# A change to a kernel

A Trainium2 kernel in raw Bass. Each change is traced through the code before it is run; then its result is given, and at the end why.

## The inputs

From the reference program:

~~~python
kernel_name = 'mk_flamingo_gated_d4_seqx_r8_8317c4'
~~~

The reference program's inputs, by name, type and shape:

~~~text
x: float32 [4, 256, 128]
ctx_1024: float32 [4, 256, 128]
mask_1x1xSxS2_ik1: int32 [1, 1, 256, 256]
g_xattn: float32 [4]
g_ffn: float32 [4]
L0_xattn_wq: float32 [128, 128]
L0_xattn_wk: float32 [128, 128]
L0_xattn_wv: float32 [128, 128]
L0_xattn_wo: float32 [128, 128]
L0_ffn_classifier_weight: float32 [40, 128]
L0_ffn_e_score_correction_bias: float32 [40]
L0_ffn_gate_up_proj: float32 [40, 128, 128]
L0_ffn_down_proj: float32 [32, 128, 64]
L1_xattn_Wq: float32 [128, 128]
L1_xattn_bq: float32 [128]
L1_xattn_Wk: float32 [128, 128]
L1_xattn_bk: float32 [128]
L1_xattn_Wv: float32 [128, 128]
L1_xattn_bv: float32 [128]
L1_xattn_Wo: float32 [128, 128]
L1_xattn_bo: float32 [128]
L1_ffn_gate_w: float32 [16, 128]
L1_ffn_w_gate_up: float32 [16, 128, 128]
L1_ffn_w_down: float32 [16, 64, 128]
L1_ffn_shared_w_gate: float32 [352, 128]
L1_ffn_shared_w_up: float32 [352, 128]
L1_ffn_shared_w_down: float32 [128, 352]
L1_ffn_shared_gate_w: float32 [1, 128]
L2_xattn_w_q: float32 [128, 128]
L2_xattn_w_kv: float32 [128, 16]
L2_xattn_w_o: float32 [128, 128]
L2_ffn_ws1: float32 [128, 128]
L2_ffn_bs1: float32 [128]
L2_ffn_ws2: float32 [128, 128]
L2_ffn_bs2: float32 [128]
L2_ffn_We1: float32 [31, 128, 128]
L2_ffn_Be1: float32 [31, 128]
L2_ffn_We2: float32 [31, 128, 128]
L2_ffn_Be2: float32 [31, 128]
L2_ffn_Wr: float32 [128, 31]
L2_ffn_br: float32 [31]
L3_xattn_wq: float32 [128, 128]
L3_xattn_bq: float32 [128]
L3_xattn_wk: float32 [128, 128]
L3_xattn_bk: float32 [128]
L3_xattn_wv: float32 [128, 128]
L3_xattn_bv: float32 [128]
L3_xattn_wo: float32 [128, 128]
L3_xattn_bo: float32 [128]
L3_ffn_Wg: float32 [128, 8]
L3_ffn_W1: float32 [8, 128, 256]
L3_ffn_b1: float32 [8, 256]
L3_ffn_W2: float32 [8, 256, 128]
L3_ffn_b2: float32 [8, 128]
~~~

## The kernel

This version passes the check below. Parts that the changes do not touch are left out, as marked.

~~~python
from contextlib import ExitStack
import numpy as np
import concourse.bass as bass
from concourse import mybir
B, S, D, H, HD = 4, 256, 128, 16, 8
N = B * S
P = 128
NT = N // P
TB = S // P
NHALF, HALF = 2, 512
HGRP = 4
KSLOTS = 3
# ... lines 13 to 33 left out
NW, WQ, WK = 4, S // 4, S // 2
WSTART = (0, 32, 96, 128)
def even(L):
    return ROUTE[L]["E"] + ROUTE[L]["E"] % 2
def build(nc, t, out):
# ... lines 39 to 41 left out
    with ctx:
# ... lines 43 to 47 left out
        xn = sb("xn", [P, NT, D])
        xhi, xlo = sb("xhi", [P, N], f32r), sb("xlo", [P, N], f32r)
# ... lines 50 to 55 left out
        ident = consts[:, C_ID:C_ID + P]
# ... lines 57 to 60 left out
        gtan = sb("gtan", [P, 8])
# ... lines 62 to 111 left out
        onrm = xn
        onT = qf
# ... lines 114 to 152 left out
        PS = ctx.enter_context(nc.psum_tensor("PS", [P, 8, HALF], f32))
# ... lines 154 to 163 left out
        ln_var, ln_rstd, ln_xn, ln_tr, ln_xhi = sem("ln_var"), sem("ln_rstd"), sem("ln_xn"), sem("ln_tr"), sem("ln_xhi")
        ln_xlo, wq_split = sem("ln_xlo"), sem("wq_split")
# ... lines 166 to 170 left out
        kz_set, kz_flag, kz_in = sem("kz_set"), sem("kz_flag"), [sem(f"kz_in{b}") for b in range(B)]
        ac = {n: sem("ac_" + n) for n in ("kin", "kine", "kfreq", "kfe", "qin", "qine", "qfreq", "prod", "corr", "top",
# ... lines 173 to 179 stand in the diff
        emask_in, nmstep = sem("emask_in"), sem("nmstep")
        at_nmd = [sem(f"at_nmd{g}") for g in range(4)]
        rt = {n: sem("rt_" + n) for n in ("logits", "shift", "exp", "tab", "tr", "hi", "lo")}
# ... lines 183 to 192 left out
        before = [[sum(len(range(k, ROUTE[M]["ENT"], RING)) for M in range(L)) for k in range(RING)] for L in range(4)]
        UP_AHEAD = 2
        BY_PE = 2
        LOADED = {True: (0, 1), False: (0, 1)}
# ... lines 197 to 200 left out
        LAG = 10
        NU = B * H
# ... lines 203 to 206 left out
        KV_MIX, KV_LN, KV_V2 = 2, 7, 6
        k_before = [sum(c[0] == "k" for c in chunks[:n]) for n in range(len(chunks) + 1)]
        keys_done = {1: 2, 3: 9, 2: 11}
        kz_full = {1: [64] * B, 2: [128] + [0] * (B - 1), 3: [192] + [128] * (B - 1)}
        def in_window(b, n):
            return slice(b * S + WSTART[n], b * S + WSTART[n] + WK)
# ... lines 213 to 228 stand in the diff
            return 6 + kept % 2 if glu else 4 + kept
        @block.sync
        def _(sp):
# ... lines 232 to 262 left out
            def shift_windows():
# ... lines 264 to 266 left out
                for n in (1, 2):
                    first = P - WSTART[n]
# ... lines 269 to 288 left out
            def load_ring(L, w, cols):
                M = mo[L]
                n = ROUTE[L]["ENT"]
                halves = LOADED[L < 2]
# ... lines 293 to 347 left out
            def attention(L):
                A, pre = at, earlier(L)
                for G in range(4 * B):
                    b, a = divmod(G, 4)
                    sp.wait_ge(A["nmc"], pre["nmc"] + G + 1)
                    for part in range(2):
                        rows = slice(SROWS + part, P, 32)
                        dst = qwin[rows, G, :] if L == 2 else qst[rows, a, b * S:(b + 1) * S]
                        sp.dma_start(dst.bitcast(f32), nmT[part * HGRP:(part + 1) * HGRP, a, :]).then_inc(at_nmd[a], 16)
# ... lines 357 to 374 left out
        def _(pool):
            pool.memset(zerob[:, :], 0.0).then_inc(set_pool, 1)
            pool.memset(mhalf[:, :], -0.5).then_inc(set_pool, 1)
            pool.memset(ones_col[:, :], 1.0).then_inc(set_pool, 1)
# ... lines 379 to 387 stand in the diff
                ups = 2 * P if glu else P
                def split(step, slot, pair, c, ready):
                    w = ring[:, slot, c]
                    ones = ones_col[:, :].broadcast_to([P, c.stop - c.start])
                    pool.tensor_tensor(wpair[:, pair, 0, c], w, ones, ALU.mult).then_inc(M["wstep"], 1)
                    pool.wait_ge(M["wstep"], step)
                    pool.tensor_tensor(wpair[:, pair, 1, c], ring[:, slot, c], wpair[:, pair, 0, c].bitcast(f32),
                                       ALU.subtract).then_inc(ready, 1)
# ... lines 396 to 404 left out
                def add_tokens(i):
                    pool.tensor_scalar(xn[:, i, :], xn[:, i, :], gzero[:, i:i + 1], None, ALU.mult).then_inc(topped, 1)
                    pool.wait_ge(topped, 2 * i + 1)
                    pool.tensor_tensor(x[:, i, :], x[:, i, :], xn[:, i, :], ALU.add).then_inc(topped, 1)
                hidden_part(0, 0, 16 * (before[L][0] + 1), first=True)
                for e in range(RING):
# ... lines 411 to 413 left out
                    if e == 0:
                        layer_norm(2 * L + 1)
                        pool.wait_ge(rt["tab"], L + 1)
# ... lines 417 to 423 left out
                for e in range(RING * groups(n), n):
# ... lines 425 to 428 left out
                    if L == 0:
                        first = RING - 1 + 2 * (e - RING * groups(n))
# ... lines 431 to 443 left out
            def split_maxima(L):
                for G in range(4 * B):
                    b, g = divmod(G, 4)
                    done = 4 * B * (L - 1) + G
                    nm, part = negmax[:, b, :, 4 * g:4 * g + 4], nmpart[:, G, :, :, :]
# ... lines 449 to 455 left out
                    pool.tensor_tensor(part[:, :, 1, :], nm, part[:, :, 0, :].bitcast(f32),
                                       ALU.subtract).then_inc(at["nmp"], 1)
                    pool.wait_ge(at["nmp"], done + 1)
            def output_bias(L):
# ... lines 460 to 464 left out
                pool.tensor_scalar(bo[L][:, :], bo[L][:, :], gtan[:, L:L + 1], None, ALU.mult).then_inc(biased, 1)
                pool.wait_ge(biased, n + 1)
                pool.wait_ge(ln_xn, NT * (2 * L + 1))
                pool.tensor_tensor(x[:, :, :], x[:, :, :], bo[L][:, :].unsqueeze(1).broadcast_to([P, NT, D]),
                                   ALU.add).then_inc(biased, 1)
# ... lines 470 to 484 left out
        def _(pe):
# ... lines 486 to 499 stand in the diff
                o = PS[:, key_bank(n), :]
# ... lines 501 to 536 left out
            def autocorrelation():
# ... lines 538 to 594 left out
                for b in range(B):
                    mm = pe.matmul(PS[:, 4 + b // 2, (b % 2) * S:(b % 2 + 1) * S], mixo[:, b * P:(b + 1) * P],
                                   vo[:, b * S:(b + 1) * S], start=True, stop=True)
                    if b % 2 == 1:
# ... lines 599 to 612 stand in the diff
            def turn_rows(L):
                pe.wait_ge(rt["tab"], L + 1)
                for i in range(NT):
                    mm = pe.transpose(PS[0:EP, row_bank(L, i // 4), (i % 4) * P:(i % 4 + 1) * P], wtab[:, i, :], ident)
                    if i % 4 == 3:
                        mm.then_inc(rt["tr"], 1)
            def turn_back(L, hf):
                pe.wait_ge(y_out, NHALF * L + hf + 1)
# ... lines 621 to 739 left out
            def attention(L):
# ... lines 741 to 749 left out
                                           start=(k == 0), stop=(k == TB - 1))
                    mm.then_inc(A["u"], 1)
# ... lines 752 to 758 stand in the diff
                        pe.wait_ge(A["qe"], pre["qe"] + (a + 3 if L == 2 else a + 4))
                    pe.matmul(PS[:, bank, :], w[:, 0, :], xhi[:, c], start=True, stop=False)
                    pe.matmul(PS[:, bank, :], w[:, 0, :], xlo[:, c], start=False, stop=False)
                    mm = pe.matmul(PS[:, bank, :], w[:, 1, :], xhi[:, c], start=False, stop=(L == 2))
# ... lines 763 to 798 left out
                def window_maxima(v):
                    G, pair = divmod(v, 2)
# ... lines 801 to 812 left out
                def window_scores(w):
                    G, pair = divmod(w, 2)
# ... lines 815 to 848 left out
                def shifted_scores(w):
# ... lines 850 to 862 left out
                    mm.then_inc(A["st"], 1)
                def weigh_values(b, g):
# ... lines 865 to 870 left out
                    for k in range(TB):
                        for j in range(4):
                            h = 4 * g + j
                            v = 9 * ((TB * b + k) * H + h)
                            mm = pe.matmul(PS[32 * j:32 * j + 32, 4 + g // 2, (g % 2) * S:(g % 2 + 1) * S],
                                           vflat[L][:, v:v + 32], pT[:, (H * b + h) % 8, k * S:(k + 1) * S],
                                           start=(k == 0), stop=(k == TB - 1), skip_group_check=True)
                    mm.then_inc(A["pv"], 1)
                def turn_outputs(b, q, pair):
                    bank = 6 if b == B - 1 and q == 1 else 7
                    if q == 0 and pair == 0:
                        pe.wait_ge(A["oe"], pre["oe"] + b + 1)
                    if bank == 6:
                        pe.wait_ge(A["nmc"], pre["nmc"] + 4 * B)
                    elif pair == 0 and b + q > 0:
                        pe.wait_ge(A["on"], pre["on"] + TB * b + q)
                    elif pair == 0:
                        pe.wait_ge(A["qe"], pre["qe"] + adds["qe"])
                    for g in (2 * pair, 2 * pair + 1):
# ... lines 890 to 909 stand in the diff
                    for p in range(NU + LAG):
                        if p < NU:
# ... lines 912 to 914 left out
                        if p == 2:
                            if L == 3:
                                pe.wait_ge(A["ue"], B)
                            layer_norm(2 * L, (1,))
                        if p in Q_AT:
                            project_queries(1, Q_AT.index(p), 7)
                        w = p - LAG
                        if w >= 0:
# ... lines 923 to 939 stand in the diff
                            window_maxima(p)
                        if p in (2, 3, 5, 6):
# ... lines 942 to 957 left out
                    keep_busy(3, 4)
                    for pair in range(2):
                        turn_outputs(B - 2, 1, pair)
                (window_loop if L == 2 else loop)()
# ... lines 962 to 980 stand in the diff
            layer_norm(1, (0,))
            window_tiles(0)
            route(0, 0)
            layer_norm(1, (1,))
            window_tiles(1)
            route(0, 1)
# ... lines 987 to 1002 stand in the diff
                act.wait_ge(kv_mm, n + 1)
                act.activation(key_hi[L][:, hf * HALF:(hf + 1) * HALF], PS[0:rows, key_bank(n), :], ACT.Identity,
# ... lines 1005 to 1011 left out
            def values(n):
                kind, L, hf = chunks[n]
                act.wait_ge(kv_mm, n + 1)
                if L == 2:
                    act.activation(vall[2][:, :, 0, 0:HD].rearrange("p (b n) d -> p b n d", n=NW)[:, :, 0:NW:NW - 1, :],
                                   PS[:, 6 + n % 2, 0:NT * HD].rearrange("p (b t d) -> p b t d", b=B, d=HD),
                                   ACT.Copy).then_inc(kv_out, 1)
                else:
                    act.activation(vall[L][:, 4 * hf:4 * hf + 4, :, 0:HD],
                                   PS[:, 6 + n % 2, :].rearrange("p (t h d) -> p t h d", t=4, h=H),
                                   ACT.Copy).then_inc(kv_out, 1)
            def spread_picks():
                act.activation(pick.rearrange("k (e f) -> k e f", e=2 * BY_PE),
                               consts[0:2 * EP, C_ID3:C_ID3 + 2 * BY_PE].unsqueeze(2).broadcast_to([2 * EP, 2 * BY_PE, P // 2]),
                               ACT.Copy).then_inc(astep, 1)
            def route(L):
                SM = ROUTE[L]["SM"]
                act.wait_ge(rt["shift"], L + 1)
                act.activation(probs[:, :, 0:SM], shifted[:, :, 0:SM], ACT.Exp).then_inc(rt["exp"], 1)
                if L == 1:
                    act.activation(zsg[:, :], picked[:, :, 16], ACT.Exp, scale=-1.0).then_inc(rt["exp"], 1)
                func = ACT.Silu if L < 2 else (ACT.Gelu if L == 2 else ACT.Relu)
                act.activation(warm[:, :], gates[:, 0:1], func).then_inc(astep, 1)
            def experts(L, glu):
# ... lines 1036 to 1085 left out
                act.activation(yT[:, 0:HALF], PS[:, 0, :], ACT.Copy, scale=gtan[:, 4 + L:5 + L]).then_inc(y_out, 1)
                act.wait_ge(M["y"], UP_AHEAD + 2 * n)
                act.activation(yT[:, HALF:N], PS[:, 1, :], ACT.Copy, scale=gtan[:, 4 + L:5 + L]).then_inc(y_out, 1)
            def attention(L):
                A, sc = at, SCALE[L]
                pre = earlier(L)
                def take_masked(b):
                    act.wait_ge(A["u"], b + 1)
                    act.activation(umask[:, b, :, :], PS[:, U_BANK[b], 0:TB * H * 9].rearrange("p (q n) -> p q n", q=TB),
                                   ACT.Copy).then_inc(A["ue"], 1)
# ... lines 1096 to 1099 left out
                def copy_max(G):
                    b, g = divmod(G, 4)
                    act.wait_ge(A["nmt"], pre["nmt"] + G + 1)
                    if L > 1 or b > 0:
                        act.wait_ge(at_nmd[g], 32 * (B * (L - 1) + b))
# ... lines 1105 to 1110 stand in the diff
                        act.wait_ge(A["ot"], pre["ot"] + TB * b)
                    o = oT[:, :]
                    if L == 2:
                        o = o.rearrange("p (a n q) -> p n a q", a=TB * HGRP, n=NW)
                    act.activation(o, banks(4), ACT.Copy).then_inc(A["oe"], 1)
# ... lines 1116 to 1127 left out
                def loop():
                    copy_max(0)
                    for w in range(NU):
                        if w % 4 == 0 and (w + 4) // 4 < 4 * B:
                            copy_max((w + 4) // 4)
                        if w + LAG in Q_AT:
# ... lines 1134 to 1143 stand in the diff
                        if a % 2 == 1:
                            copy_max(a // 2)
                    copy_max(2)
                    for w in range(NUW):
                        if w % 2 == 0 and w // 2 + 3 < 4 * B:
                            copy_max(w // 2 + 3)
# ... lines 1150 to 1157 stand in the diff
                    if w >= 8:
                        act.wait_ge(A["pv"], pre["pv"] + (w - 8) // 4 + 1)
# ... lines 1160 to 1168 stand in the diff
                    for n in (KV_LN + 2, KV_LN + 3):
                        key_low(n)
            def zero_keys(first, last):
                blocks = kz[:, 1:KSLOTS, :, :].rearrange("p s h n -> p (s h n)").rearrange("p (c a n) -> p c a n", a=2, n=HALF)
                for c in range(first, last):
                    act.activation(blocks[:, c, :, :], zerob[:, :].unsqueeze(1).broadcast_to([P, 2, HALF]),
                                   ACT.Copy).then_inc(kz_set, 1)
# ... lines 1176 to 1182 left out
            act.activation(gtan[:, :], gates[:, :], ACT.Tanh).then_inc(gate_ready, 1)
            act.wait_ge(ac["kin"], 1)
            act.activation(dft_k[:, 0:HALF], PS[:, 0, :], ACT.Copy).then_inc(ac["kine"], 1)
            zero_keys(4, 6)
            act.wait_ge(ac["qin"], 1)
            act.activation(dft_q[:, 0:HALF], PS[:, 2, :], ACT.Copy).then_inc(ac["qine"], 1)
            zero_keys(6, 8)
            for f in range(2):
                act.wait_ge(ac["kfreq"], f + 1)
                act.activation(kfreq[:, f, :], PS[:, 4 + f, :], ACT.Copy).then_inc(ac["kfe"], 1)
            act.wait_ge(ac["z"], 1)
            act.activation(vo[:, :], banks(4), ACT.Copy).then_inc(ac["ze"], 1)
# ... lines 1195 to 1200 left out
            act.activation(vo[:, :], banks(4), ACT.Copy).then_inc(ac["voe"], 1)
# ... lines 1202 to 1204 left out
            act.activation(mixo, PS[:, 0, :], ACT.Copy).then_inc(ac["moe"], 1)
# ... lines 1206 to 1208 left out
            layer_norm(1)
            values(KV_V2)
            spread_picks()
            route(0)
            experts(0, True)
            for L in range(1, 4):
                attention(L)
                layer_norm(2 * L + 1, (1,))
                route(L)
                experts(L, L < 2)
        @block.vector
        def _(dve):
            steps = [0]
            def link(ins):
                steps[0] += 1
                ins.then_inc(dstep, 1)
                dve.wait_ge(dstep, steps[0])
            def run(instructions):
                for n, ins in enumerate(instructions):
# ... lines 1228 to 1249 stand in the diff
                        add(hf)
                    if hf == 0:
                        ln_statistics(s, 0)
                if s > 0:
                    ln_apply(s, 0)
                    ln_statistics(s, 1)
                    ln_turned(s, (0,))
                    ln_apply(s, 1)
                    if s == 1:
                        ln_turned(s, (1,))
                    return
# ... lines 1261 to 1274 stand in the diff
                run(dve.tensor_copy(wrpair[L][:, 0:E[L]], wr[L][:, :]) for L in range(4))
                run(dve.tensor_tensor(wrpair[L][:, E[L]:2 * E[L]], wr[L][:, :], wrpair[L][:, 0:E[L]].bitcast(f32),
                                      ALU.subtract) for L in range(4))
            def autocorrelation():
# ... lines 1279 to 1282 left out
                dve.tensor_copy(identb[:, :], ident).then_inc(set_dve, 1)
                dve.tensor_scalar(minus[:, :], ident, -1.0, None, ALU.mult).then_inc(set_dve, 1)
                dve.wait_ge(ac["kin"], 2)
                dve.tensor_copy(dft_k[:, HALF:N], PS[:, 1, :]).then_inc(ac["kine"], 1)
# ... lines 1287 to 1289 left out
                dve.tensor_scalar(brow[0:2, :], brow_in, consts[0:2, C_SGN + 2:C_SGN + 3], None, ALU.mult).then_inc(bias_rows, 1)
                dve.wait_ge(bias_rows, 1)
                dve.scalar_tensor_tensor(out=brow[0:2, :], in0=brow_in, scalar=consts[0:2, C_SGN + 3:C_SGN + 4],
                                         in1=brow[0:2, :].bitcast(f32), op0=ALU.mult, op1=ALU.add).then_inc(bias_rows, 1)
                dve.wait_ge(ac["qin"], 2)
                dve.tensor_copy(dft_q[:, HALF:N], PS[:, 3, :]).then_inc(ac["qine"], 1)
                dve.wait_ge(bias_rows, 2)
                prepare_routing()
                for n, (qx, kx) in enumerate(((0, 0), (0, 1), (1, 1), (1, 0))):
                    dve.wait_ge(ac["kfe"], kx + 1)
                    dve.wait_ge(ac["qfreq"], qx + 1)
                    dve.tensor_tensor(prod[:, (0, 3, 1, 2)[n], :], PS[:, 6 + qx, :], kfreq[:, kx, :], ALU.mult).then_inc(ac["prod"], 1)
                dve.wait_ge(ac["prod"], 4)
                dve.tensor_tensor(prod[:, 4, :], prod[:, 2, :], prod[:, 3, :], ALU.subtract).then_inc(ac["prod"], 1)
                dve.tensor_copy(eye[:, :], ident).then_inc(set_dve, 1)
                for L in (2, 3):
                    dve.tensor_copy(b2pair[L][:, 0, :], b2[L]).then_inc(set_dve, 1)
                    dve.wait_ge(set_dve, 2 * L)
                    dve.tensor_tensor(b2pair[L][:, 1, :], b2[L], b2pair[L][:, 0, :].bitcast(f32),
                                      ALU.subtract).then_inc(set_dve, 1)
# ... lines 1310 to 1317 left out
                dve.tensor_tensor(w0, top, corr8[:, :, 0:1].broadcast_to([P, B, TOPLAGS]), ALU.subtract).then_inc(ac["top"], 1)
# ... lines 1319 to 1331 left out
                dve.tensor_tensor(mixT.rearrange("p b (h r) -> p b h r", h=H),
                                  mix8[:, :, :].unsqueeze(2).broadcast_to([P, B, H, HD]),
                                  consts[:, C_BLK:C_BLK + H].unsqueeze(1).unsqueeze(3).broadcast_to([P, B, H, HD]),
                                  ALU.mult).then_inc(ac["mix"], 1)
                dve.wait_ge(gate_ready, 1)
            def route(L):
                r = ROUTE[L]
                E, SM, K = r["E"], r["SM"], r["K"]
# ... lines 1340 to 1346 stand in the diff
                link(dve.tensor_copy(raw, lg[:, :, :, even(L):even(L) + E]))
                link(dve.tensor_tensor(raw, lg[:, :, :, 0:E], raw, ALU.add))
                if L == 2:
                    link(dve.tensor_tensor(scores[:, :, 0:E], scores[:, :, 0:E],
                                           br2[:, :].unsqueeze(1).broadcast_to([P, NT, E]), ALU.add))
                if L == 0:
                    link(dve.tensor_reduce(rmax[:, :], shifted[:, :, 0:SM], AX.X, ALU.max))
                    dve.tensor_tensor(shifted[:, :, 0:SM], shifted[:, :, 0:SM],
                                      rmax[:, :].unsqueeze(2).broadcast_to([P, NT, SM]), ALU.subtract).then_inc(rt["shift"], 1)
                    dve.wait_ge(rt["exp"], 1)
# ... lines 1357 to 1364 left out
                if L > 0:
                    dve.tensor_tensor(shifted[:, :, 0:SM], scores[:, :, 0:SM], top8[:, :, 0:1].broadcast_to([P, NT, SM]),
                                      ALU.subtract).then_inc(rt["shift"], 1)
# ... lines 1368 to 1370 left out
                if L > 0:
                    dve.wait_ge(rt["exp"], L + 2)
# ... lines 1373 to 1402 left out
            def experts(L, glu):
# ... lines 1404 to 1456 left out
                if L == 3:
                    for hf in range(NHALF):
                        dve.wait_ge(y_turned, NHALF * L + hf + 1)
                        xs = x[:, 4 * hf:4 * hf + 4, :].rearrange("p a n -> p (a n)")
                        dve.tensor_tensor(xs, PS[:, 2 + hf, :], xs, ALU.add).then_inc(x_done, 1)
# ... lines 1462 to 1477 left out
            def attention(L):
                A, pre = at, earlier(L)
                def finish_queries(hf, a, bank):
                    dst = queries(L, hf, a)
                    dve.wait_ge(A["qt"], pre["qt"] + HGRP * hf + a + 1)
                    dve.scalar_tensor_tensor(out=dst, in0=PS[:, bank, :], scalar=consts[:, C_SGN + 1:C_SGN + 2],
                                             in1=dst.bitcast(f32), op0=ALU.mult, op1=ALU.add).then_inc(A["qe"], 1)
                for a in range(HGRP if L == 2 else 1):
                    finish_queries(0, a, 2 + a)
                if L == 2:
                    ln_turned(4, (1,))
                def normalise(b, q):
                    dve.wait_ge(A["ot"], pre["ot"] + TB * b + q + 1)
                    o = PS[:, 6 if b == B - 1 and q == 1 else 7, :].rearrange("p (h c) -> p h c", h=H)[:, :, 0:9]
                    if L == 3:
                        dve.wait_ge(A["em"], b + 1)
                        link(dve.tensor_tensor(ocor[:, q, :, :], umask[:, b, q, :].rearrange("p (h c) -> p h c", h=H),
                                               emask[:, b, q, :].unsqueeze(2).broadcast_to([P, H, 9]), ALU.mult))
                        link(dve.tensor_tensor(ocomb[:, q, :, :], o, ocor[:, q, :, :], ALU.add))
                        o = ocomb[:, q, :, :]
                    link(dve.reciprocal(orec[:, q, :], o[:, :, 8]))
                    dve.tensor_tensor(onrm[:, TB * b + q, :].rearrange("p (h d) -> p h d", h=H), o[:, :, 0:HD],
                                      orec[:, q, :].unsqueeze(2).broadcast_to([P, H, HD]), ALU.mult).then_inc(A["on"], 1)
                for v in range(NUW if L == 2 else 0):
                    G, pair = divmod(v, 2)
                    b, n = divmod(G, NW)
                    dve.wait_ge(A["s"], pre["s"] + v + 1)
                    dve.tensor_reduce(negmax[:, b, pair, HGRP * n:HGRP * (n + 1)],
                                      PS[:, v % 2, :].rearrange("p (j k) -> p j k", j=HGRP), AX.X, ALU.max,
                                      negate=True).then_inc(A["mx"], 1)
# ... lines 1508 to 1515 left out
                for v in range(0 if L == 2 else NU):
                    b, h = divmod(v, H)
                    dve.wait_ge(A["s"], pre["s"] + v + 1)
                    if L == 1:
                        dve.tensor_reduce(negmax[:, b, :, h], PS[:, v % 2, :].rearrange("p (q k) -> p q k", q=TB),
                                          AX.X, ALU.max, negate=True).then_inc(A["mx"], 1)
                    else:
                        if v >= 2:
                            dve.wait_ge(A["mx"], pre["mx"] + v - 1)
# ... lines 1525 to 1528 left out
                        ins.then_inc(A["mx"], 1)
                    if L == 3 and h % HGRP == HGRP - 1:
                        dve.wait_ge(A["mx"], pre["mx"] + v + 1)
# ... lines 1532 to 1537 left out
                    if v == 9:
                        ln_turned(2 * L, (1,))
                    if v - 2 in Q_AT:
                        finish_queries(1, Q_AT.index(v - 2), 7)
                    if v >= LAG + H and (v - LAG) % H in (7, 11):
# ... lines 1543 to 1560 stand in the diff
            experts(0, True)
            for L in range(1, 4):
# ... lines 1563 to 1591 left out
def band_windows():
    part, own = np.divmod(np.arange(WQ), 32)
    out = []
    for n, first in enumerate(WSTART):
# ... lines 1596 to 1611 left out
def arrays(i):
# ... lines 1613 to 1626 left out
    for L, (wq, wk, wv, wo) in att.items():
# ... lines 1628 to 1636 left out
    for L in range(4):
# ... lines 1638 to 1640 left out
    def glu(gate, up, down):
        pair = lambda w: w.reshape(-1, P, D)
# ... lines 1643 to 1675 left out
~~~

## The check

Each version is built for the chip and then run in the instruction-level simulator with its race detector on. The run must end, and the outputs must be finite and agree with the reference within bounds. A version can fail by a data race, a semaphore race, a deadlock, NaN or inf, wrong values, a read of memory that it has not written, or a refusal by the build. The simulator fills memory that was never written with NaN and refuses most reads of bytes that still belong to an earlier tile. The race detector takes semaphore waits and drains, with what follows from them, as order. Queue order serves between TensorE's matmuls and transposes, except in the row-tile case below; on another engine it does not order a compute instruction's write after an earlier compute instruction's read, whatever the distance. It also counts as data races, when nothing orders them, two engines on one PSUM bank and 32-partition quadrant, reads included; two matmuls from different row tiles of one tiling mode into one bank and quadrant; and two Pool instructions in which different Q7 cores both read or both write the same 16 partitions, the cores being counted from each operand's start partition. A wait on an engine's compute instruction covers its earlier compute instructions. Most reads of SBUF or PSUM bytes last written under another tensor's name are refused, padding included.

## Change 1, to the kernel above

~~~diff
--- before.py
+++ after.py
@@ -173,7 +173,8 @@
                                           "exp", "mix", "mo", "moe", "z", "ze", "vo", "voe", "out")}
         adds = dict(q=8, qt=8, qe=8, s=B * H, mx=B * H, nmp=4 * B, nmt=4 * B, nmc=4 * B,
                     st=B * H, p=B * H, pv=4 * B, oe=B, ot=TB * B, on=TB * B, fin_t=2, fin_e=2, fin=2)
-        adds_of = {1: adds, 2: dict(adds, s=2 * B * NW, mx=2 * B * NW, st=2 * B * NW, p=2 * B * NW, pv=2 * B), 3: adds}
+        adds_of = {1: dict(adds, fin_t=3, fin_e=3, fin=3), 2: dict(adds, s=2 * B * NW, mx=2 * B * NW, st=2 * B * NW, p=2 * B * NW, pv=2 * B),
+                   3: dict(adds, fin_t=3, fin_e=3, fin=3)}
         def earlier(L):
             return {n: sum(adds_of[M][n] for M in range(1, L)) for n in adds}
         at = {n: sem(f"at_{n}") for n in (*adds, "u", "ue", "em")}
@@ -213,16 +214,32 @@
         qwin = qst[:, :, :].rearrange("p a n -> p (a n)").rearrange("p (g n) -> p g n", g=4 * B)
         def queries(L, hf, a):
             return qwin[:, 8 * hf:8 * hf + 8, a * WQ:(a + 1) * WQ] if L == 2 else qst[:, a, hf * HALF:(hf + 1) * HALF]
-        def turned_bank(s, hf):
+        def ln_parts(s):
+            return ((0, 4), (4, 6), (6, 8)) if s in (3, 7) else ((0, 4), (4, 8))
+        def ln_count(s, part, first=0):
+            return sum(len(ln_parts(M)) for M in range(first, s)) + part + 1
+        def columns(s, part):
+            a, z = ln_parts(s)[part]
+            return slice(a * P, z * P)
+        def turned(s, part):
+            if len(ln_parts(s)) == 3:
+                return PS[:, 1, :] if part == 0 else PS[:, 4, (part - 1) * 2 * P:part * 2 * P]
             if s == 1:
-                return 2 + hf
-            return 3 if s > 1 and s % 2 == 1 and hf == 0 else 6 + hf
+                return PS[:, 2 + part, :]
+            return PS[:, 3 if s > 1 and s % 2 == 1 and part == 0 else 6 + part, :]
+        def output_parts(L):
+            return ln_parts(2 * L + 1)
+        def projected(L, part):
+            if len(output_parts(L)) == 3:
+                return (PS[:, 1, :], PS[:, 0, 2 * P:4 * P], PS[:, 2, 0:2 * P])[part]
+            return PS[:, 1 + part, :]
+        logits_done = [sum(len(output_parts(M)) for M in range(L + 1)) for L in range(4)]
         def groups(entries):
             return (entries - 1) // RING
         def rows_loaded(L, k, before):
             return 16 * loads_before[L][k] + (32 if L < 2 else 16) * before
         def key_bank(n):
-            return n % 2 + (6 if n < KV_LN + 2 else 4)
+            return 6 + n % 2 if n < KV_LN + 2 else 3 + 2 * (n % 2)
         def row_bank(L, hf):
             return hf if L < 2 else 6 + hf
         def gate_bank(glu, kept):
@@ -379,9 +396,9 @@
             pool.memset(brow[:, :].bitcast(f32), 0.0).then_inc(set_pool, 1)
             pool.memset(ones2[:, :].bitcast(f32), 1.0).then_inc(set_pool, 1)
             def layer_norm(s):
-                for hf in range(NHALF):
-                    pool.wait_ge(ln_var, NHALF * s + hf + 1)
-                    c = slice(4 * hf, 4 * hf + 4)
+                for part in range(len(ln_parts(s))):
+                    pool.wait_ge(ln_var, ln_count(s, part))
+                    c = slice(*ln_parts(s)[part])
                     pool.tensor_tensor(rstd[:, c], veps[:, c], mhalf[:, c], ALU.pow).then_inc(ln_rstd, 1)
             def split_weights(L, glu):
                 M, n = mo[L], ROUTE[L]["ENT"]
@@ -486,14 +503,15 @@
             def keep_busy(bank, count):
                 for _ in range(count):
                     pe.matmul(PS[:, bank, :], zerob[:, 0:P], zerob[:, :], start=True, stop=True, skip_group_check=True)
-            def layer_norm(s, halves=(0, 1)):
-                for hf in halves:
-                    pe.wait_ge(ln_xn, NT * s + 4 * hf + 4)
-                    for k in range(4):
-                        o = PS[:, turned_bank(s, hf), k * P:(k + 1) * P]
+            def layer_norm(s, parts=(0, 1)):
+                for part in parts:
+                    a, z = ln_parts(s)[part]
+                    pe.wait_ge(ln_xn, NT * s + z)
+                    for k in range(z - a):
+                        o = turned(s, part)[:, k * P:(k + 1) * P]
                         if s == 4:
-                            o = PS[:, 6 + hf, k // 2 * S:(k // 2 + 1) * S].rearrange("p (n t q) -> p n t q", n=NW, t=TB)[:, :, k % 2, :]
-                        mm = pe.transpose(o, xn[:, 4 * hf + k, :], ident)
+                            o = turned(s, part)[:, k // 2 * S:(k // 2 + 1) * S].rearrange("p (n t q) -> p n t q", n=NW, t=TB)[:, :, k % 2, :]
+                        mm = pe.transpose(o, xn[:, a + k, :], ident)
                     mm.then_inc(ln_tr, 1)
             def key_value(n):
                 kind, L, hf = chunks[n]
@@ -599,14 +617,14 @@
                         mm.then_inc(ac["out"], 1)
                 for n in range(KV_MIX, KV_V2):
                     key_value(n)
-            def route(L, hf):
+            def route(L, part):
                 E = even(L)
-                if L == 0 and hf == 0:
+                if L == 0 and part == 0:
                     pe.wait_ge(ld_route, 16 * 9)
-                pe.wait_ge(ln_xlo, 2 * NHALF * L + hf + 1)
-                for i in range(4 * hf, 4 * hf + 4):
+                pe.wait_ge(ln_xlo, ln_count(2 * L + 1, part, 1))
+                for i in range(*output_parts(L)[part]):
                     c = slice(i * P, (i + 1) * P)
-                    o = PS[:, (6 if L else 0) + hf, (i % 4) * 2 * E:(i % 4 + 1) * 2 * E]
+                    o = PS[:, (6 if L else 0) + i // 4, (i % 4) * 2 * E:(i % 4 + 1) * 2 * E]
                     pe.matmul(o, xhi[:, c], wrpair[L][:, :], start=True, stop=True)
                     mm = pe.matmul(o[:, 0:E], xlo[:, c], wrpair[L][:, 0:E], start=False, stop=True, skip_group_check=True)
                 mm.then_inc(rt["logits"], 1)
@@ -752,7 +770,7 @@
                 def project_queries(hf, a, bank):
                     c, w = slice(hf * HALF, (hf + 1) * HALF), wqpair[:, :, a * P:(a + 1) * P]
                     if a == 0:
-                        pe.wait_ge(ln_xlo, NHALF * (2 * L - 1) + hf + 1)
+                        pe.wait_ge(ln_xlo, ln_count(2 * L, hf, 1))
                     if hf == 0 and a == 0:
                         pe.wait_ge(wq_split, 2 * L)
                     if hf == 1:
@@ -890,20 +908,23 @@
                         mm = pe.transpose(PS[:, bank, g * P:(g + 1) * P], oT[:, g * S + q * P:g * S + (q + 1) * P], ident)
                     if pair == 1:
                         mm.then_inc(A["ot"], 1)
-                def turn_normalised(hf):
-                    pe.wait_ge(A["on"], pre["on"] + 4 * hf + 4)
-                    if hf == 0:
+                def turn_normalised(part):
+                    a, z = output_parts(L)[part]
+                    pe.wait_ge(A["on"], pre["on"] + z)
+                    if part == 0:
                         pe.wait_ge(A["mx"], pre["mx"] + adds_of[L]["mx"])
-                    for k in range(4):
-                        mm = pe.transpose(PS[:, 0, k * P:(k + 1) * P], onrm[:, 4 * hf + k, :], ident)
+                    else:
+                        pe.wait_ge(A["fin_e"], pre["fin_e"] + part)
+                    for k in range(z - a):
+                        mm = pe.transpose(PS[:, 0, k * P:(k + 1) * P], onrm[:, a + k, :], ident)
                     mm.then_inc(A["fin_t"], 1)
-                def project_outputs(hf):
-                    pe.wait_ge(A["fin_e"], pre["fin_e"] + hf + 1)
-                    if hf == 1:
+                def project_outputs(part):
+                    a, z = output_parts(L)[part]
+                    pe.wait_ge(A["fin_e"], pre["fin_e"] + part + 1)
+                    if z == NT:
                         pe.wait_ge(A["p"], pre["p"] + adds_of[L]["p"])
-                    for k in range(4):
-                        i = 4 * hf + k
-                        mm = pe.matmul(PS[:, 1 + hf, k * P:(k + 1) * P], onT[:, i * P:(i + 1) * P],
+                    for i in range(a, z):
+                        mm = pe.matmul(projected(L, part)[:, (i - a) * P:(i - a + 1) * P], onT[:, i * P:(i + 1) * P],
                                        wo[L][:, :], start=True, stop=True)
                     mm.then_inc(A["fin"], 1)
                 def loop():
@@ -923,17 +944,22 @@
                             shifted_scores(w)
                             if w >= 5 and w % 4 == 1:
                                 weigh_values(*divmod((w - 5) // 4, 4))
-                            if w >= H and w % H in (5, 9):
+                            if w >= H and w % H in (5, 9 if w < 3 * H else 8):
                                 for pair in range(2):
-                                    turn_outputs(w // H - 1, w % H // 9, pair)
+                                    turn_outputs(w // H - 1, w % H // 8, pair)
                         if p % 4 == 1 and 0 <= (p - 5) // 4 < 4 * B:
                             turn_max((p - 5) // 4)
-                        if p == NU + 2:
+                        if p == NU + 1:
                             turn_normalised(0)
+                        if p == NU + 3:
+                            project_outputs(0)
+                        if p == NU + 4:
+                            turn_normalised(1)
                         if p == NU + 6:
-                            project_outputs(0)
+                            project_outputs(1)
+                    layer_norm(2 * L + 1, (0,))
                     weigh_values(B - 1, 3)
-                    keep_busy(3, 4)
+                    route(L, 0)
                 def window_loop():
                     for p in range(NUW + LAGW):
                         if p < NUW:
@@ -962,19 +988,27 @@
                 for q in range(TB):
                     for pair in range(2):
                         turn_outputs(B - 1, q, pair)
-                layer_norm(2 * L + 1, (0,))
-                keep_busy(5, 4)
-                turn_normalised(1)
-                keep_busy(5, 3)
-                project_outputs(1)
-                route(L, 0)
+                if L == 2:
+                    layer_norm(5, (0,))
+                    keep_busy(5, 4)
+                    turn_normalised(1)
+                    keep_busy(5, 3)
+                    project_outputs(1)
+                    route(2, 0)
+                else:
+                    layer_norm(2 * L + 1, (1,))
+                    keep_busy(5, 2)
+                    turn_normalised(2)
+                    keep_busy(5, 2)
+                    project_outputs(2)
+                    route(L, 1)
                 if L == 1:
                     for n in (KV_LN + 2, KV_LN + 3):
                         key_value(n)
                     for n in (KV_LN + 2, KV_LN + 3):
                         key_rest(n)
                 else:
-                    keep_busy(5, 15)
+                    keep_busy(5, 15 if L == 2 else 12)
             pe.wait_ge(set_pool, 1)
             keep_busy(7, 14)
             autocorrelation()
@@ -987,16 +1021,16 @@
             experts(0, True)
             for L in range(1, 4):
                 attention(L)
-                layer_norm(2 * L + 1, (1,))
-                route(L, 1)
+                last = len(output_parts(L)) - 1
+                layer_norm(2 * L + 1, (last,))
+                route(L, last)
                 experts(L, L < 2)
         @block.scalar
         def _(act):
-            def layer_norm(s, halves=(0, 1)):
-                for hf in halves:
-                    act.wait_ge(ln_tr, NHALF * (s - 1) + hf + 1)
-                    c = slice(hf * HALF, (hf + 1) * HALF)
-                    act.activation(xhi[:, c], PS[:, turned_bank(s, hf), :], ACT.Copy).then_inc(ln_xhi, 1)
+            def layer_norm(s, parts=(0, 1)):
+                for part in parts:
+                    act.wait_ge(ln_tr, ln_count(s, part, 1))
+                    act.activation(xhi[:, columns(s, part)], turned(s, part), ACT.Copy).then_inc(ln_xhi, 1)
             def key_high(n):
                 kind, L, hf = chunks[n]
                 rows, col = wk[L].shape[1], C_KB + KB_COL[L]
@@ -1105,6 +1139,10 @@
                     act.activation(nmT[:, g, :], PS[0:2 * HGRP, 6, 0:TB * P], ACT.Copy).then_inc(A["nmc"], 1)
                     if L == 3 and g == 3:
                         act.activation(emask[:, b, :, :], emask[:, b, :, :], ACT.Exp, scale=sc).then_inc(A["em"], 1)
+                def take_normalised(part):
+                    a, z = output_parts(L)[part]
+                    act.wait_ge(A["fin_t"], pre["fin_t"] + part + 1)
+                    act.activation(onT[:, a * P:z * P], PS[:, 0, 0:(z - a) * P], ACT.Copy).then_inc(A["fin_e"], 1)
                 def take_outputs(b):
                     act.wait_ge(A["pv"], pre["pv"] + (2 if L == 2 else 4) * (b + 1))
                     if b >= 1:
@@ -1134,10 +1172,10 @@
                             take_queries(1, Q_AT.index(w + LAG), 7)
                         if w >= H + 3 and w % H == 3:
                             take_outputs(w // H - 1)
-                        if w == NU - LAG + 4:
-                            act.wait_ge(A["fin_t"], pre["fin_t"] + 1)
-                            act.activation(onT[:, 0:HALF], PS[:, 0, :], ACT.Copy).then_inc(A["fin_e"], 1)
+                        if w in (NU - LAG + 2, NU - LAG + 5):
+                            take_normalised(0 if w == NU - LAG + 2 else 1)
                         exponentiate(w)
+                    layer_norm(2 * L + 1, (0,))
                 def window_loop():
                     for a in range(HGRP):
                         take_queries(1, a, 4 + a % 2)
@@ -1150,8 +1188,7 @@
                         if w >= 11 and w % 8 == 3:
                             take_outputs(w // 8 - 1)
                         if w == 30:
-                            act.wait_ge(A["fin_t"], pre["fin_t"] + 1)
-                            act.activation(onT[:, 0:HALF], PS[:, 0, :], ACT.Copy).then_inc(A["fin_e"], 1)
+                            take_normalised(0)
                         exponentiate(w)
                 def exponentiate(w):
                     act.wait_ge(A["st"], pre["st"] + w + 1)
@@ -1160,9 +1197,9 @@
                     act.activation(pT[:, w % 8, :], PS[:, 2 + w % 2, :], ACT.Exp, scale=sc).then_inc(A["p"], 1)
                 (window_loop if L == 2 else loop)()
                 take_outputs(B - 1)
-                layer_norm(2 * L + 1, (0,))
-                act.wait_ge(A["fin_t"], pre["fin_t"] + 2)
-                act.activation(onT[:, HALF:N], PS[:, 0, :], ACT.Copy).then_inc(A["fin_e"], 1)
+                last = len(output_parts(L)) - 1
+                layer_norm(2 * L + 1, (last - 1,))
+                take_normalised(last)
                 if L == 1:
                     for n in (KV_LN + 2, KV_LN + 3):
                         key_high(n)
@@ -1228,22 +1265,22 @@
                     steps[0] += 1
                     ins.then_inc(dstep, 1)
                 dve.wait_ge(dstep, steps[0])
-            def ln_statistics(s, hf):
-                tiles = range(4 * hf, 4 * hf + 4)
+            def ln_statistics(s, part):
+                c = slice(*ln_parts(s)[part])
+                tiles = range(*ln_parts(s)[part])
                 run(dve.bn_stats(stats[:, i, :], x[:, i, :]) for i in tiles)
                 run(dve.bn_aggr(mv[:, i, :], stats[:, i, :]) for i in tiles)
-                c = slice(4 * hf, 4 * hf + 4)
                 dve.tensor_scalar(veps[:, c], mv[:, c, 1], LN_EPS, None, ALU.add).then_inc(ln_var, 1)
-            def ln_apply(s, hf):
-                dve.wait_ge(ln_rstd, NHALF * s + hf + 1)
-                for i in range(4 * hf, 4 * hf + 4):
+            def ln_apply(s, part):
+                dve.wait_ge(ln_rstd, ln_count(s, part))
+                for i in range(*ln_parts(s)[part]):
                     dve.tensor_scalar(xn[:, i, :], x[:, i, :], mv[:, i, 0:1], rstd[:, i:i + 1],
                                       ALU.subtract, ALU.mult).then_inc(ln_xn, 1)
-            def ln_turned(s, halves=(0, 1)):
-                for hf in halves if s > 0 else ():
-                    dve.wait_ge(ln_xhi, NHALF * (s - 1) + hf + 1)
-                    c = slice(hf * HALF, (hf + 1) * HALF)
-                    dve.tensor_tensor(xlo[:, c], PS[:, turned_bank(s, hf), :], xhi[:, c].bitcast(f32), ALU.subtract).then_inc(ln_xlo, 1)
+            def ln_turned(s, parts=(0, 1)):
+                for part in parts if s > 0 else ():
+                    dve.wait_ge(ln_xhi, ln_count(s, part, 1))
+                    c = columns(s, part)
+                    dve.tensor_tensor(xlo[:, c], turned(s, part), xhi[:, c].bitcast(f32), ALU.subtract).then_inc(ln_xlo, 1)
             def layer_norm(s, add=None):
                 for hf in range(NHALF):
                     if add:
@@ -1261,14 +1298,16 @@
                 ln_statistics(s, 1)
                 for hf in range(NHALF):
                     ln_apply(s, hf)
+            def add_tiles(a, z, o, g, ready, count):
+                dve.wait_ge(ready, count)
+                xs = x[:, a:z, :].rearrange("p a n -> p (a n)")
+                if g is None:
+                    link(dve.tensor_tensor(xs, o, xs, ALU.add))
+                else:
+                    link(dve.scalar_tensor_tensor(out=xs, in0=o, scalar=gtan[:, g:g + 1], in1=xs,
+                                                  op0=ALU.mult, op1=ALU.add))
             def add_half(hf, bank, g, ready, count):
-                dve.wait_ge(ready, count)
-                xs = x[:, 4 * hf:4 * hf + 4, :].rearrange("p a n -> p (a n)")
-                if g is None:
-                    link(dve.tensor_tensor(xs, PS[:, bank, :], xs, ALU.add))
-                else:
-                    link(dve.scalar_tensor_tensor(out=xs, in0=PS[:, bank, :], scalar=gtan[:, g:g + 1], in1=xs,
-                                                  op0=ALU.mult, op1=ALU.add))
+                add_tiles(4 * hf, 4 * hf + 4, PS[:, bank, :], g, ready, count)
             def prepare_routing():
                 dve.wait_ge(ld_route, 16 * 9)
                 E = [even(L) for L in range(4)]
@@ -1340,7 +1379,7 @@
                 if L < 2:
                     dve.sem_inc(mo[L]["gated"], UP_AHEAD)
                 dve.sem_inc(mo[L]["hid"], UP_AHEAD)
-                dve.wait_ge(rt["logits"], NHALF * (L + 1))
+                dve.wait_ge(rt["logits"], logits_done[L])
                 lg = PS[:, (6 if L else 0):(8 if L else 2), 0:4 * 2 * even(L)].rearrange("p b (t w) -> p b t w", t=4)
                 scores = picked if L else shifted
                 raw = scores[:, :, 0:E].rearrange("p (b t) e -> p b t e", b=2)
@@ -1543,18 +1582,32 @@
                         normalise((v - LAG) // H - 1, (v - LAG) % H // 11)
                 if L != 2:
                     dve.wait_ge(biased, 2 if L == 1 else 4)
+                s = 2 * L + 1
+                def add_output(part):
+                    add_tiles(*output_parts(L)[part], projected(L, part), L, A["fin"], pre["fin"] + part + 1)
+                    ln_statistics(s, part)
                 normalise(B - 2, 0)
-                add_half(0, 1, L, A["fin"], pre["fin"] + 1)
-                ln_statistics(2 * L + 1, 0)
-                normalise(B - 2, 1)
-                ln_apply(2 * L + 1, 0)
-                for q in range(TB):
-                    normalise(B - 1, q)
-                ln_turned(2 * L + 1, (0,))
-                add_half(1, 2, L, A["fin"], pre["fin"] + 2)
-                ln_statistics(2 * L + 1, 1)
-                ln_apply(2 * L + 1, 1)
-                ln_turned(2 * L + 1, (1,))
+                if L == 2:
+                    add_output(0)
+                    normalise(B - 2, 1)
+                    ln_apply(s, 0)
+                    for q in range(TB):
+                        normalise(B - 1, q)
+                    ln_turned(s, (0,))
+                else:
+                    normalise(B - 2, 1)
+                    add_output(0)
+                    ln_apply(s, 0)
+                    add_output(1)
+                    ln_apply(s, 1)
+                    ln_turned(s, (0,))
+                    for q in range(TB):
+                        normalise(B - 1, q)
+                    ln_turned(s, (1,))
+                last = len(output_parts(L)) - 1
+                add_output(last)
+                ln_apply(s, last)
+                ln_turned(s, (last,))
             autocorrelation()
             layer_norm(1, lambda hf: add_half(hf, 4 + hf, 0, ac["out"], hf + 1))
             route(0)
~~~

### Trace

1. Hunks in order.
- `adds_of`: fin_t, fin_e, fin become 3 for L=1 and 3, and stay 2 for L=2.
- New helpers: `ln_parts`, `ln_count`, `columns`, `turned`, `output_parts`, `projected`, `logits_done`. `key_bank` becomes 3 or 5 for late chunks (was 4 or 5).
- Pool `layer_norm`: waits `ln_var` by part.
- PE: `layer_norm`, `route`, `project_queries`, `turn_normalised`, `project_outputs`, loop schedule, tail, final route.
- ACT: `layer_norm`, `take_normalised`, loop, tail.
- DVE: `ln_*`, `add_tiles`, route wait, attention tail.

2. Counts. `ln_parts(s)` has three parts for s=3 and 7. Attention L=1 uses 2L+1=3, L=3 uses 7, L=2 uses 5 with two. `ln_count(s, part, 1)`: s=1 gives part+1; s=2 gives 2+part+1; s=3 gives 4+part+1; s=4 gives 7+part+1; s=7 gives 2+2+3+2+2+2=13, plus part+1. `ln_var` and `ln_rstd` count from s=0: s=3 part 0 is 7; s=4 is 10. Each part increments `ln_tr`, `ln_xhi`, `ln_xlo`, `ln_var` and `ln_rstd` once. `ln_xn` is per tile, 8 per s, so `NT*s+z` holds. `logits_done` is 2, 5, 7, 10, matching parts for s=1, 3, 5, 7. Other uses of these counters in omitted lines, such as `experts`, cannot be checked.

3. Could the Pool program block? Pool `layer_norm(2L+1)` sits in `split_weights` at e==0 and runs three parts, each after DVE's `ln_var`. The count of calls is unchanged, and parts come in DVE order.

4. PE order in `loop` for L=1 or 3, with NU=64 and LAG=10, so p runs to 73. p=65: `turn_normalised(0)` needs `on` 4, `mx` all, tiles b=0 and 1. p=67: `project_outputs(0)`. p=68: `turn_normalised(1)` needs `on` 6 (b=2 both q). p=70: `project_outputs(1)`. After the loop: `layer_norm(s,(0,))`, `weigh_values(3,3)`, `route(L,0)`.

5. Do the `turn_outputs` calls fit? w%16 in (5,9) for w<48, (5,8) for w≥48. `w % H // 8`: 5 gives 0, 9 gives 1, 8 gives 1. w=53 (p=63) and w=56 (p=66) turn b=2, q=0 and 1. `on` 6 thus needs ot from p=66, before p=68. q=1 for b=2 uses bank 7 and waits `on` pre+2*2+1=5, which is `normalise(2,0)`. DVE runs `normalise(B-2,0)` straight after its v loop and that waits `ot` 5, issued at w=53. That is consistent.

6. In the DVE v loop, b<2 normalises occur at v≥26 with (v-10)%16 in (7,11): v=33, 37, 49, 53 give b=0 and 1. `//11` gives 0 and 1. w for b=1,q=1 is 41 at p=51; DVE at v=53 waits it. Fine.

7. ACT order: in the loop, w=56 runs `take_normalised(0)`, then exponentiate(56); w=59 runs `take_normalised(1)`. ACT index w=56 is where scores w+? matter: PE `shifted_scores(w)` runs at p=w+10, so st 56 arrives at p=66 and `fin_t` part 0 at p=65. PE at p=66 runs shifted_scores(56), needing a `p` slot from exponentiate(54), as pT/PSUM banks 2+w%2 alternate. At p=67 shifted_scores(57) needs p(55), fine, and `project_outputs(0)` needs `fin_e` 1, which ACT does at w=56 after exponentiate(55). PE's p=65 has issued `turn_normalised(0)` after shifted_scores(55), so no cycle.

8. p=68: shifted_scores(58) needs p(56), after take 0; then `turn_normalised(1)` waits `fin_e` pre+1 and `on` 6. ACT w=57, 58, then `take_normalised(1)` at w=59 waits `fin_t` 2, issued at p=68. PE p=69: shifted_scores(59) needs exponentiate(57). p=70: shifted_scores(60) needs exponentiate(58), then `project_outputs(1)` needs `fin_e` 2, done at ACT w=59 before exponentiate(59). No cycle.

9. ACT's other waits: `copy_max` for w%4==0 ends at w=56, (60)//4=15, G=15, waiting `nmt` from `turn_max(15)`, at p with (p-5)//4=15 and p%4==1: p=65. Within p=65 it precedes `turn_normalised(0)`. DVE needs `mx` only through the v loop; split maxima are Pool's. `exponentiate(w)` for w≥8 waits pv (w-8)//4+1: w=63 needs pv 14; `weigh_values((w-5)//4)` at w=61 is index 14, giving 15; index 15 follows the loop. Fine.

10. PE after the loop: `layer_norm(s,(0,))` waits `ln_xn` 4 for s. DVE must have done normalise(2,0), normalise(2,1), add_output(0) (waits fin 1, from p=67), `ln_apply`. All are issued by p=70. Pool rstd comes in `split_weights`; before it, `split_maxima` and `output_bias` order is unprinted but the same point served earlier. Then `weigh_values(3,3)` waits for exponentiate(63). ACT reaches its loop end after exponentiate(63), which needs st 64 from p=73, then `layer_norm(s,(0,))` waits `ln_tr`, issued before `weigh_values`. PE `route(L,0)` waits `ln_xlo` for part 0, from DVE `ln_turned(s,(0,))`, after `add_output(1)` (fin 2, p=70) and `ln_apply(s,1)`. No cycle.

11. ACT's take_outputs(3) waits pv for `weigh_values(3,3)`, done before `route(L,0)`. DVE normalise(3,q) follows `ln_turned(s,(0,))` and waits `ot` from PE `turn_outputs(3,q)`, after `route(L,0)`, which `ln_xlo` frees. No cycle.

12. Overwriting of xn: `onrm = xn`. `ln_apply(s,0)` writes xn tiles 0–3; PE `turn_normalised(0)` read them before. DVE got `fin` 1, whose matmuls follow `turn_normalised(0)` on PE. `ln_apply(s,1)` writes tiles 4 and 5 after `fin` 2, again later than `turn_normalised(1)`. Part 2 waits `fin` 3. The normalised tiles 6 and 7 are written by normalise(3,q) and nothing else in between. Closed by `add_tiles`' `dve.wait_ge(ready, count)`.

13. xhi/xlo reuse: ACT `layer_norm(s,(0,))` now writes xhi columns 0–511, which `project_queries(0,…)` read earlier; `ln_tr` comes from PE after those matmuls in order. `onT = qf` written in columns a*P:z*P, tiles 4–5 at w=59. Are tiles 512–767 of qf still read? In the old code the second half's onT write came after the loop. What qf holds is unprinted: queries are named `qst`, and qf appears by alias only. In autocorrelation it is dead by L=1, and no printed attention line uses it.

14. PSUM banks. `projected` part 0: bank 1. Bank 1 is a maxima bank (v%2), last read by DVE v=63, covered by the `mx` wait in `turn_normalised(0)`. Part 1: bank 0 columns 256–511. `turn_normalised(1)` writes bank 0 columns 0–255, after `fin_e` 1. `project_outputs(1)` writes bank 0 after `fin_e` 2, when ACT has read columns 0–255. Does DVE read bank 0 half against other users? `add_output(1)` reads bank 0; next bank 0 write is `turn_normalised(2)`, waiting `fin_e` pre+2 and `on` 8. `on` 8 is DVE normalise(3,1), after `add_output(1)`. Ordered. ACT's take 2 waits `fin_t` 3. Good.

15. Part 2: bank 2 columns 0–255, guarded by `p` all in `z == NT`. Bank 1 then takes `turned(s,0)` transposes: PE after `ln_xn`, after DVE's add of bank 1. ACT reads bank 1, then DVE `ln_turned` after `ln_xhi`. Bank 1 next use is `experts`, unprinted, after route.

16. `turned` parts 1 and 2: bank 4, columns 0–255 and 256–511. Bank 4 is the pv bank, g//2=0; ACT take_outputs(3) reads banks 4 and 5 as `banks(4)`. PE `layer_norm(s,(1,))` follows `turn_outputs(3,·)`, which waits `oe` for b=3, when q==0. So it is ordered. Part 2 writes bank 4 while part 1 is read by ACT or DVE? Part 2 waits `ln_xn` 8, done by DVE after `ln_turned(s,(1,))`, which waited for ACT's `ln_xhi`. Good.

17. `keep_busy(5, 2)` writes bank 5 after `oe`: fine. The count-12 run likewise. Later key chunks use bank 3 or 5: n = 9 → 5, n = 10 → 3. KV_LN+2=9, +3=10. Bank 3 is st bank 2+w%2; exponentiate(63) reads it, and `project_outputs(2)` waited `p` all. The `key_value` reads and `kv_out` waits are unprinted. Bank 4 now holds ln, hence the move. `key_rest`, `key_high` and `key_low` use `key_bank`, with `take_outputs` ended. Bank 3 in experts or `layer_norm(4)`: s=4 uses 6+part. `values(n)` uses 6+n%2 for KV_V2=6, unchanged. In the old `turned_bank`, s=3 part 0 was bank 3, now not used.

18. Route banks: 6 and 7. `route(L,0)` now runs before `turn_outputs(3,·)`, writing bank 6 with tiles 0–3: `o = PS[:, 6 + i // 4, …]`. Which accesses of bank 6 follow? `turn_outputs(B-1,1)` has `bank = 6 if b == B - 1 and q == 1 else 7`. It transposes g=0..3 over bank 6 columns 0–511. The logits of tiles 0–3 sit in columns 0 to 4*2E of bank 6, and DVE reads them only in `route(L)` after `logits_done[L]`, later. In the old order `route(L, 0)` came after all `turn_outputs`.

19. So is there a cure? `mm` transposes overwrite: turn_outputs(3,1,pair 0) writes columns 0–255 and pair 1 columns 256–511 of bank 6, all 128 partitions. `2E` for four tiles is at least a few columns from 0 up, so tile 0 logits are lost. Condition: tail loop `for q in range(TB): for pair in range(2): turn_outputs(B - 1, q, pair)` is kept as context, after `(window_loop if L == 2 else loop)()`. But lines 872–889 printed show `bank = 6 if b == B - 1 and q == 1 else 7` unchanged. Does the range of g cover it? `for g in (2 * pair, 2 * pair + 1): ... PS[:, bank, g * P:(g + 1) * P]`: yes, g=0 writes columns 0–127.

20. Does anything rewrite bank 6 with logits for tiles 0–3 afterwards? `route(L,1)` handles tiles 4–5 into bank 7, `route(L,2)` tiles 6–7 into bank 7. None touches bank 6. So DVE `lg = PS[:, 6:8, 0:8E]` reads transposed oT values as logits of tokens 0–511, in layers 1 and 3.

21. Is it a race rather? All writes are TensorE, in program order, same full-array tile, and DVE normalise(3,1) waits `ot`. No different-engine access meets `route(L,0)` on bank 6: copy_max reads of bank 6 precede it, `turn_max(15)` at p=65, and `nmc` for G=15 at ACT w=56; PE's `weigh_values(3,3)` needs exponentiate(63), later on ACT, though its exact wait is unprinted. `turn_outputs` itself waits `nmc` only later. A wait on `ln_xlo` also follows ACT's `xhi` work, issued after all copy_max. So `route(L,0)` is ordered after ACT's reads.

22. Values are likely finite: oT transposes are finite and the softmax subtracts the maximum, so NaN is not expected. Expert picks and weights for half the tokens in L=1 are wrong, visible in the output.

23. Weighing. Deadlock and races close on printed waits; the certain fault is `route(L, 0)` leaving logits in bank 6 and `turn_outputs(3, 1, ·)` overwriting them before DVE reads. The forecast is finite wrong values.

Verdict before the run: it gives wrong values (chance of passing: 6 in 100).

### Result

The version failed with a data race.

~~~text
PsumBankConflict: PSUM bank conflict (core 0): Activation READ(PS) and the earlier PE WRITE(PS) both use PSUM bank 4, partitions 0-31, and nothing orders them: the earlier instruction is PE instruction #995 and engine Activation is only synchronized with PE instructions through #993.
Prior Instruction I-2967 :  PE Matmult out=[dt.float32@PS_set+2432:[[4096, 128], [1, 128]]] in=[dt.float32@consts_set:[[1984, 128], [1, 128]], dt.float32@xn_set+896:[[1024, 128], [1, 128]]] start_tensor_calc=True stop_tensor_calc=True is_transpose=True tile_size=(128, 128) tile_position=(0, 0)  update:S[ln_tr]++1
Current Instruction I-5863 : ACT Activation wait:S[ln_tr]>=6 out=[dt.float32r@xhi_set+512:[[1024, 128], [1, 256]]] in=[dt.float32@PS_set+2048:[[4096, 128], [1, 256]], 0, 1, 0] func=ActivationFunctionType.Copy  update:S[ln_xhi]++1
~~~

## Trying a fix

PE #995 (I-2967) transposes tile 7 (xn+896) into bank 4 column 384: part 2 of layer norm 3. ACT I-5863 reads column 0 into xhi+512 on `ln_tr` >= 6: part 1, since `ln_count(3, 1, 1)` is 6. Attention already converts part 1; the unchanged `layer_norm(2 * L + 1, (1,))` in ACT's main loop repeats it once part 2 is written and never converts part 2. The three-part `ln_parts` set this off. ACT must take the last part, as PE does. Step 18's overwrite also stands: `route(L, 0)` fills bank 6 before `turn_outputs(3, 1)`. It has to follow `normalise(3, 1)`; after `turn_normalised(2)`, whose `on` wait counts all 8 tiles, both that write and DVE's read are past.

~~~diff
--- before.py
+++ after.py
@@ -960,5 +960,4 @@
                     layer_norm(2 * L + 1, (0,))
                     weigh_values(B - 1, 3)
-                    route(L, 0)
                 def window_loop():
                     for p in range(NUW + LAGW):
@@ -1000,4 +999,5 @@
                     keep_busy(5, 2)
                     turn_normalised(2)
+                    route(L, 0)
                     keep_busy(5, 2)
                     project_outputs(2)
@@ -1251,5 +1251,5 @@
             for L in range(1, 4):
                 attention(L)
-                layer_norm(2 * L + 1, (1,))
+                layer_norm(2 * L + 1, (len(output_parts(L)) - 1,))
                 route(L)
                 experts(L, L < 2)
~~~

ACT now waits for `ln_tr` 7 and 16 in layers 1 and 3, reads part 2 and lets `ln_turned` finish; layer 2 still takes part 1. Logits of tiles 0 to 3 survive in bank 6, and `logits` still counts three parts. DVE gives part 0 of `ln_xlo` before `normalise(3, 0)`, so the moved route closes no cycle. The left-out expert waits, which may still count two parts, and the aliases of `qf` remain the risk. Chance of passing: 77 in 100.

The patched version passed the check.

The run confirms that the patched version passes as a whole, not on a chip. It cures both faults, though the two bank 6 hunks and the scalar hunk were only run together. It gives up routing part 0 ahead of `turn_outputs(3, ·)`. "It has to follow `normalise(3, 1)`" holds only while that turn stays in bank 6: bank 7 for it when L is not 2, chosen in both `turn_outputs` and `normalise`, would by the printed code also separate the two uses (not run).

## Why change 1 failed

The check, and the PSUM page of the Trainium skill, let no two engines touch one bank and quadrant unordered, even at different columns. Before the change every layer norm had two parts, so a literal `(1,)` was always the last one and its wait covered the last transposes.

A chip would be exposed too: the page reports `PSUM_COLLISION` and wrong reads on overlap. In layer 1 the repeated read also lifts `ln_xhi` to 7, so DVE's `ln_turned(s, (last,))` can read bank 4 without awaiting part 2's transposes, and `xhi` for tiles 6 and 7 keeps its earlier contents (not run).

The trace in hindsight. Step 2 went wrong: "Each part increments `ln_tr`, `ln_xhi`, `ln_xlo`, `ln_var` and `ln_rstd` once." In layers 1 and 3 it fails for `ln_xhi`, which part 1 raises twice and part 2 never; the scalar engine's calls were not listed. Step 1 noted the changed final route on PE, but no step visited the matching scalar loop, which the change leaves alone. Writing its sequence for L = 1 gives parts 0, 1, 1.

Step 16's "Good" on bank 4 checked only the reads that come before part 2 is written, not the scalar read after it. Step 23's claim that races close on printed waits is false, and its forecast of finite wrong values was not reached: the race stopped the run first.

The second fault, steps 18 to 20, stands by the code. That fault's effect alone was not run.

To carry over. When a stage is split into more parts, list on every engine the part numbers it handles, call by call and including unchanged top-level calls, and check that each part appears there as often as the counters assume and that its wait reaches that part's own increment.
